# A change to a kernel

A Trainium2 kernel in raw Bass. Each change is traced through the code before it is run; then its result is given, and at the end why.

## The inputs

From the reference program:

~~~python
kernel_name = 'mk_adaln_d1_jaxref_r8_3aa023'
~~~

The reference program's inputs, by name, type and shape:

~~~text
L0_attn_x: float32 [4, 1024, 256]
L0_attn_Wk: float32 [256, 256]
L0_attn_bk: float32 [256]
L0_attn_Wv: float32 [256, 256]
L0_attn_bv: float32 [256]
L0_attn_Wr: float32 [256, 256]
L0_attn_br: float32 [256]
L0_attn_Wo: float32 [256, 256]
L0_attn_bo: float32 [256]
L0_attn_tmk: float32 [1, 1, 256]
L0_attn_tmv: float32 [1, 1, 256]
L0_attn_tmr: float32 [1, 1, 256]
L0_attn_time_decay: float32 [256]
L0_attn_time_first: float32 [256]
L0_ffn_gate_w: float32 [8, 256]
L0_ffn_Wg: float32 [8, 256, 64]
L0_ffn_Wu: float32 [8, 256, 64]
L0_ffn_Wd: float32 [8, 64, 256]
L0_ffn_sWg: float32 [256, 128]
L0_ffn_sWu: float32 [256, 128]
L0_ffn_sWd: float32 [128, 256]
L0_c: float32 [4, 256]
L0_wmod: float32 [256, 1536]
~~~

## The kernel

This version passes the check below. Parts that the changes do not touch are left out, as marked.

~~~python
from collections import namedtuple
from contextlib import ExitStack
import concourse.bass as bass
from concourse import mybir
ALU = mybir.AluOpType
ACT = mybir.ActivationFunctionType
AX = mybir.AxisListType
F32 = mybir.dt.float32
F32R = mybir.dt.float32r
P = 128
B, T, H = 4, 1024, 256
KH = H // P
CH = 512
TT = CH // P
NC = B * T // CH
E, M = 8, 64
NP = E * M // P
NB = NP + 1
EPS = 1e-5
START = -1e30
K, V, R, O = range(4)
EXP_SET = "natural_log_exp_and_others"
SILU_SET = "silu_and_others"
Chunk = namedtuple("Chunk", "n batch half")
def chunk(n):
    return Chunk(n, n // 2, n % 2)
def chunk_in_loop(i, offset):
    return Chunk(2 * i + offset, i + offset // 2, offset % 2)
def adaln_rwkv_moe(nc, x, Wk, bk, Wv, bv, Wr, br, Wo, bo, tmk, tmv, tmr, time_decay, time_first,
                   gate_w, Wg, Wu, Wd, sWg, sWu, sWd, cond, wmod, out):
    x_chunks = x.rearrange("b (g t p) h -> (b g) p t h", t=TT, p=P)
    out_chunks = out.rearrange("b (g t p) h -> (b g) p t h", t=TT, p=P)
    with ExitStack() as ctx:
        def sb(name, shape, dt=F32):
            return ctx.enter_context(nc.sbuf_tensor(name, shape, dt))
        def sem(name):
            return ctx.enter_context(nc.semaphore(name))
        ident = sb("ident", [P, P])
        ones_r = sb("ones_r", [P, P], F32R)
# ... lines 40 to 42 left out
        rows = sb("rows", [24, P])
        cols = sb("cols", [P, 24])
        condT = sb("condT", [P, 2 * B])
        decay = sb("decay", [P, KH])
        modc = sb("modc", [P, 4, KH, B])
        gb = sb("gb", [P, B, H])
        bo_b = sb("bo_b", [P, H])
# ... lines 50 to 52 left out
        bias_r = sb("bias_r", [P, B, H], F32R)
        WT = sb("WT", [P, 4, KH, H])
        WoG = sb("WoG", [P, B, KH, H])
# ... lines 56 to 62 left out
        x_in = [sb(f"x_in{h}", [P, TT, H]) for h in range(2)]
# ... lines 64 to 68 left out
        ev = sb("ev", [P, KH, CH])
# ... lines 70 to 80 left out
        wmod_sb = pool_x[:, :].rearrange("p (k q) -> p k q", k=KH)
        x1 = [pool_x[:, h * TT * H:(h + 1) * TT * H].rearrange("p (t h) -> p t h", t=TT) for h in range(2)]
# ... lines 83 to 89 left out
        ga = pool_a[:, NB * H:NB * H + B * H].rearrange("p (b h) -> p b h", b=B)
# ... lines 91 to 95 left out
        mm = [ctx.enter_context(nc.psum_tensor(f"mm{i}", [P, CH], F32)) for i in range(4)]
        yo = [ctx.enter_context(nc.psum_tensor(f"yo{i}", [P, CH], F32)) for i in range(2)]
        tp = ctx.enter_context(nc.psum_tensor("tp", [P, CH], F32))
        cb = ctx.enter_context(nc.psum_tensor("cb", [P, CH], F32))
# ... lines 100 to 115 left out
                self.h_done = sem(f"{name}_h_done")
        norm1, norm2 = Norm("n1"), Norm("n2")
        gabo = ga
        gmag = norm2.xn[:, :, :].rearrange("p (b g) h -> p b g h", b=2)
        rows_in, cond_in, sq_in, up_in, dn_in, bo_in, gw_in = (
            sem(n) for n in ("rows_in", "cond_in", "sq_in", "up_in", "dn_in", "bo_in", "gw_in"))
        consts_done, ident_done, sel_done = sem("consts_done"), sem("ident_done"), sem("sel_done")
        init_done = sem("init_done")
        cols_turned, cols_done, cond_done, decay_done, rest_done = (
            sem(n) for n in ("cols_turned", "cols_done", "cond_done", "decay_done", "rest_done"))
        modc_mm, modc_done, gates_mm, gates_step, gates_done = (
            sem(n) for n in ("modc_mm", "modc_done", "gates_mm", "gates_step", "gates_done"))
        bias_step, bias_done = sem("bias_step"), sem("bias_done")
        w_turned, wt_done, wog_done, gwt_done = (
            sem(n) for n in ("w_turned", "wt_done", "wog_done", "gwt_done"))
        up_hi_done, up_lo_done, wdg_done = sem("up_hi_done"), sem("up_lo_done"), sem("wdg_done")
# ... lines 132 to 136 left out
        kvr_done = sem("kvr_done")
# ... lines 138 to 175 left out
        ROUTE_STEPS = 19
        block = ctx.enter_context(nc.Block())
        def wait(eng, s, value):
            if not (isinstance(value, int) and value <= 0):
                eng.wait_ge(s, value)
        @block.sync
        def _(sp):
            def load(c, first=False):
                if not first:
                    wait(sp, x1_done, 2 * (c.n - 1))
                sp.dma_start(x_in[c.half][:, :, :], x_chunks[c.n]).then_inc(x_loaded[c.half], 16)
            def store(c):
                wait(sp, x2_done, 2 * (c.n + 1))
                sp.dma_start(out_chunks[c.n], x1[c.half][:, :, :]).then_inc(stored[c.half], 16)
            load(chunk(0), first=True)
            for h in range(2):
                sp.sem_inc(stored[h], 16)
            for kc in range(KH):
                sp.dma_start(wmod_sb[:, kc, :], wmod[kc * P:(kc + 1) * P, :]).then_inc(cond_in, 16)
            load(chunk(1), first=True)
            sp.dma_start(bo_b[:, :], bo.rearrange("(a h) -> a h", a=1).to_broadcast([P, H])
                         ).then_inc(bo_in, 16)
            for kc in range(KH):
                sp.dma_start(w_up[:, kc, 0, P:].rearrange("p (e m) -> p e m", m=M),
                             Wg[:, kc * P:(kc + 1) * P, :].rearrange("e p m -> p e m")).then_inc(up_in, 16)
                sp.dma_start(w_up[:, kc, 0, 0:P], sWg[kc * P:(kc + 1) * P, :]).then_inc(up_in, 16)
            sp.dma_start(w_dn[:, 1:, :], Wd.rearrange("(i e) m h -> (e m) i h", e=2)).then_inc(dn_in, 16)
            sp.dma_start(w_dn[:, 0, :], sWd).then_inc(dn_in, 16)
            load(chunk(2))
            with sp.Fori(0, 2) as i:
# ... lines 206 to 211 left out
            for h in range(2):
                sp.wait_ge(stored[h], 16 * (NC // 2 + 1))
        @block.gpsimd
        def _(pool):
            nc.gpsimd.memset(ident[:, :], 0.0).then_inc(consts_done, 1)
            nc.gpsimd.memset(sel_f[:, :, :], 0.0).then_inc(consts_done, 1)
            nc.gpsimd.memset(small[:, 0, :], EPS).then_inc(consts_done, 1)
            nc.gpsimd.memset(small[:, 1, :], -0.5).then_inc(consts_done, 1)
            nc.gpsimd.memset(small[:, 2, :], 0.0).then_inc(consts_done, 1)
            pool.wait_ge(consts_done, 5)
            nc.gpsimd.affine_select(out=ident[:, :], in_=ident[:, :], compare_op=ALU.not_equal, fill=1.0,
                                    base=0, pattern=[[-1, P]], channel_multiplier=1).then_inc(ident_done, 1)
            for part in range(2):
                pool.wait_ge(sel_done, part) if part else None
                nc.gpsimd.affine_select(
                    out=sel_f[:, :, :].rearrange("p i (e m) -> p i e m", m=M),
                    in_=sel_f[:, :, :].rearrange("p i (e m) -> p i e m", m=M),
                    compare_op=ALU.not_equal, fill=1.0, base=-E * part,
                    pattern=[[-2, NP], [-1, 2], [0, M]], channel_multiplier=1).then_inc(sel_done, 1)
            def rstd(norm, c):
                wait(pool, norm.mv_done, TT * (c.n + 1))
                wait(pool, norm.xn_done, TT * c.n)
                nc.gpsimd.tensor_tensor(norm.ve[:, :], norm.mv[:, :, 1], small[:, 0, :], ALU.add
                                        ).then_inc(norm.pool_step, 1)
                pool.wait_ge(norm.pool_step, 3 * c.n + 1)
                nc.gpsimd.tensor_tensor(norm.rstd[:, :], norm.ve[:, :], small[:, 1, :], ALU.pow
                                        ).then_inc(norm.pool_step, 1)
                pool.wait_ge(norm.pool_step, 3 * c.n + 2)
                nc.gpsimd.tensor_tensor(norm.mr[:, :], norm.mv[:, :, 0], norm.rstd[:, :], ALU.mult
                                        ).then_inc(norm.pool_step, 1)
                pool.wait_ge(norm.pool_step, 3 * c.n + 3)
                nc.gpsimd.tensor_tensor(norm.shift[:, :], small[:, 2, :], norm.mr[:, :], ALU.subtract
                                        ).then_inc(norm.rstd_done, 1)
            rstd(norm1, chunk(0))
            pool.wait_ge(up_hi_done, 4)
            for kc in range(KH):
                for gu in range(2):
                    nc.gpsimd.tensor_tensor(w_up_l[:, kc, gu, :], w_up[:, kc, gu, :],
                                            w_up_h[:, kc, gu, :].bitcast(F32), ALU.subtract
                                            ).then_inc(up_lo_done, 1)
            rstd(norm1, chunk(1))
            pool.wait_ge(dn_in, 32)
            pool.wait_ge(gates_step, 8 * B)
            for b in range(B):
                for e in range(NB):
                    nc.gpsimd.tensor_tensor(WdG[:, b, e, :], w_dn[:, e, :], gb[:, b, :], ALU.mult
                                            ).then_inc(wdg_done, 1)
            rstd(norm2, chunk(0))
            with pool.Fori(0, 3) as i:
                for offset in (1, 2):
                    rstd(norm1, chunk_in_loop(i, offset + 1))
# ... lines 263 to 265 left out
        def _(ac):
            def normalise(norm, src, c, pick_mod=True):
                wait(ac, norm.rstd_done, c.n + 1)
                wait(ac, norm.turned, KH * c.n)
                for t in range(TT):
                    nc.scalar.activation(norm.xn[:, t, :], src[:, t, :], ACT.Identity,
                                         bias=norm.shift[:, t:t + 1], scale=norm.rstd[:, t:t + 1]
                                         ).then_inc(norm.xn_done, 1)
                if pick_mod:
                    pick(norm, c)
            def pick(norm, c):
                if c.half == 0:
                    mod, first, done = (mod1, 0, mod1_done) if norm is norm1 else (mod2, 2, mod2_done)
                    nc.scalar.activation(mod[:, :, :], modc[:, first:first + 2, :, bass.ds(c.batch, 1)]
                                         .rearrange("p q k b -> p q (k b)"), ACT.Identity).then_inc(done, 1)
            def affine1(c, kc):
                ac.wait_ge(norm1.turned, KH * c.n + kc + 1)
                wait(ac, mixed_done, 3 * KH * c.n)
                ac.wait_ge(mod1_done, c.batch + 1)
                scale, shift = mod1[:, 1, kc:kc + 1], mod1[:, 0, kc:kc + 1]
                last = nc.scalar.activation(hT[c.half][:, kc, 1:CH + 1], tp[:, :], ACT.Identity,
                                            bias=shift, scale=scale)
                if c.half == 0:
                    last = nc.scalar.activation(hT[1][:, kc, 0:1], tp[:, CH - 1:CH], ACT.Identity,
                                                bias=shift, scale=scale)
                last.then_inc(norm1.h_done, 1)
            def affine2(c, kc):
                src = (tp, cb)[kc]
                ac.wait_ge(mod2_done, c.batch + 1)
                ac.wait_ge(norm2.turned, KH * c.n + kc + 1)
                scale, shift = mod2[:, 1, kc:kc + 1], mod2[:, 0, kc:kc + 1]
                nc.scalar.activation(h2_h[:, kc, :], src[:, :], ACT.Identity, bias=shift, scale=scale)
                nc.scalar.activation(h2[:, kc, :], src[:, :], ACT.Identity, bias=shift, scale=scale
                                     ).then_inc(norm2.h_done, 1)
            def add_bias(c, j):
                w, kc = divmod(j, KH)
                ac.wait_ge(kvr_mm, 3 * KH * c.n + j + 1)
                nc.scalar.activation(kvr[:, w, kc, :], mm[j % 4][:, :], ACT.Identity,
                                     bias=bias_cols[w][:, kc:kc + 1]).then_inc(kvr_done, 1)
            def part_mix(c, w):
                if w == 0:
                    wait(ac, kvr_mm, 3 * KH * c.n)
                for kc in range(KH):
                    if w == 0:
                        ac.wait_ge(norm1.h_done, KH * c.n + kc + 1)
                    nc.scalar.activation(mixed[:, w, kc, :], hT[c.half][:, kc, 0:CH], ACT.Identity,
                                         scale=rest[:, KH * w + kc:KH * w + kc + 1]).then_inc(part_mixed, 1)
            def state_exponentials(c):
                for n, j in enumerate((1, 0)):
                    ac.wait_ge(arg_done, 5 * c.n + 2 + n)
                    nc.scalar.activation(arg[:, j, :, :], arg[:, j, :, :], ACT.Exp).then_inc(exp_done, 1)
# ... lines 317 to 330 left out
            def tanh_r(c):
                ac.wait_ge(kvr_done, 3 * KH * (c.n + 1))
                nc.scalar.activation(sgm, sgm, ACT.Tanh, scale=0.5).then_inc(sgm_done, 1)
# ... lines 334 to 336 left out
            def project_and_scan(c, cur=None):
                add_bias(c, 0)
                add_bias(c, 1)
                if cur:
                    affine2(cur, 0)
                add_bias(c, 2)
                add_bias(c, 3)
                state_exponentials(c)
                if cur:
                    affine2(cur, 1)
                output_exponentials(c)
                add_bias(c, 4)
                add_bias(c, 5)
                if cur:
                    gap_exponential(cur)
                reciprocal_seed(c)
            def gap_exponential(c):
                ac.wait_ge(gap_done, c.n + 1)
                nc.scalar.activation(r1[:, 3, :], r1[:, 2, :], ACT.Exp).then_inc(gap_exp, 1)
# ... lines 356 to 382 left out
                    affine2(cur, 0)
                    affine2(cur, 1)
                    gap_exponential(cur)
            for r0, src in ((0, cond), (8, tmk), (10, tmv), (12, tmr), (14, bk), (16, bv), (18, br),
                            (20, time_decay), (22, time_first)):
                n = src.shape[0]
                ac.dma_start(rows[r0:r0 + n, :], src).then_inc(rows_in, 16)
            for w, src in enumerate((Wk, Wv, Wr, Wo)):
                ac.dma_start(w_nat[:, w, :, :], src.rearrange("(a p) h -> p a h", p=P)).then_inc(sq_in, 16)
            ac.dma_start(gw[:, :], gate_w).then_inc(gw_in, 16)
            for kc in range(KH):
                ac.dma_start(w_up[:, kc, 1, P:].rearrange("p (e m) -> p e m", m=M),
                             Wu[:, kc * P:(kc + 1) * P, :].rearrange("e p m -> p e m")).then_inc(up_in, 16)
                ac.dma_start(w_up[:, kc, 1, 0:P], sWu[kc * P:(kc + 1) * P, :]).then_inc(up_in, 16)
            nc.scalar.preload_act_table_set(SILU_SET)
            ac.wait_ge(cols_done, 1)
            nc.scalar.activation(condT[:, :], cols[:, 0:2 * B], ACT.Silu).then_inc(cond_done, 1)
            nc.scalar.preload_act_table_set(EXP_SET)
            nc.scalar.activation(decay[:, :], col["td"], ACT.Exp).then_inc(decay_done, 1)
            normalise(norm1, x_in[0], chunk(0), pick_mod=False)
            ac.wait_ge(modc_done, 4)
            pick(norm1, chunk(0))
            for kc in range(KH):
                affine1(chunk(0), kc)
            ac.wait_ge(rest_done, 1)
            for w in range(3):
                part_mix(chunk(0), w)
            for w in range(4):
                ac.wait_ge(w_turned, w + 1)
                nc.scalar.activation(WT[:, w, :, :], mm[w][:, :].rearrange("p (k h) -> p k h", k=KH),
                                     ACT.Identity, scale=-0.5 if w == O else 1.0).then_inc(wt_done, 1)
            ac.wait_ge(w_turned, 5)
            for dst in (gw_hl[:, :, 0:E], gwT[:, :, :]):
                nc.scalar.activation(dst, cb[:, 0:KH * E].rearrange("p (k e) -> p k e", k=KH),
                                     ACT.Identity).then_inc(gwt_done, 1)
            project_and_scan(chunk(0))
            ac.wait_ge(up_in, 8 * 16)
            for kc in range(KH):
                for gu in range(2):
                    nc.scalar.activation(w_up_h[:, kc, gu, :], w_up[:, kc, gu, :], ACT.Identity
                                         ).then_inc(up_hi_done, 1)
            step(None, chunk(0), chunk(1))
            with ac.Fori(0, 3) as i:
                for offset in (1, 2):
                    step(*(chunk_in_loop(i, offset + d) for d in (-1, 0, 1)))
# ... lines 428 to 434 left out
        def _(pe):
            def turn(norm, c, kc, dst):
                for t in range(TT):
                    last = nc.tensor.transpose(dst[:, t * P:(t + 1) * P], norm.xn[:, t, kc * P:(kc + 1) * P],
                                               ident[:, :])
                last.then_inc(norm.turned, 1)
            def turn1(c, kc, first=False):
                if kc == 0:
                    pe.wait_ge(norm1.xn_done, TT * (c.n + 1))
                    if not first:
                        pe.wait_ge(route_step, ROUTE_STEPS * (c.n - 2) + 1)
                else:
                    pe.wait_ge(norm1.h_done, KH * c.n + 1)
                turn(norm1, c, kc, tp)
# ... lines 449 to 452 left out
            def project(c, parts, first=False):
                for j in parts:
                    w, oc = divmod(j, KH)
                    if oc == 0:
                        pe.wait_ge(mixed_done, 3 * KH * c.n + KH * (w + 1))
                    if j >= 4:
                        pe.wait_ge(kvr_done, 3 * KH * c.n + j - 3)
                    elif not first:
                        if j % 2 == 0:
                            pe.wait_ge(silu_done, NB * (c.n - 2) + 4 + j // 2)
                        else:
                            pe.wait_ge(prod_done, NB * (c.n - 2) + 4 + j // 2)
                    for kc in range(KH):
                        last = nc.tensor.matmul(mm[j % 4][:, :], WT[:, w, kc, oc * P:(oc + 1) * P],
                                                mixed[:, w, kc, :], start=(kc == 0), stop=(kc == KH - 1))
                    last.then_inc(kvr_mm, 1)
            def output(c, tiles):
                pe.wait_ge(rw_done, c.n + 1)
                for t in tiles:
                    dst = yo[t // 2][:, (t % 2) * H:(t % 2 + 1) * H]
                    nc.tensor.matmul(dst, ones_r[:, :], bias_r[:, c.batch, :], start=True, stop=False)
                    for kc in range(KH):
                        last = nc.tensor.matmul(dst, rw[:, kc, t * P:(t + 1) * P], WoG[:, c.batch, kc, :],
                                                start=False, stop=(kc == KH - 1))
                last.then_inc(wo_mm, 1)
# ... lines 478 to 529 left out
            def step(prev, cur, nxt):
# ... lines 531 to 549 left out
                if prev:
                    up(prev, 8)
                    up(prev, 9)
                    if nxt:
                        pe.wait_ge(norm1.h_done, KH * (nxt.n + 1))
                    spread_comb(prev, 4)
                if nxt:
# ... lines 557 to 563 left out
                logits(cur)
                for t in range(1, TT):
                    down(prev, t)
            pe.wait_ge(ident_done, 1)
            pe.wait_ge(rows_in, 9 * 16)
            nc.tensor.transpose(mm[0][:, 0:24], rows[:, :], ident[0:24, 0:24]).then_inc(cols_turned, 1)
            pe.wait_ge(cond_done, 1)
            pe.wait_ge(cond_in, 2 * 16)
            for n, q in enumerate((0, 1, 3, 4)):
                for oc in range(KH):
                    for kc in range(KH):
                        at = (n * KH + oc) * B
                        last = nc.tensor.matmul(
                            mm[1][:, at:at + B], wmod_sb[:, kc, q * H + oc * P:q * H + (oc + 1) * P],
                            condT[:, :].rearrange("p (b k) -> p k b", k=KH)[:, kc, :],
                            start=(kc == 0), stop=(kc == KH - 1))
            last.then_inc(modc_mm, 1)
            pe.wait_ge(norm1.xn_done, TT)
            turn(norm1, chunk(0), 0, tp)
            pe.wait_ge(norm1.h_done, 1)
            turn(norm1, chunk(0), 1, tp)
            pe.wait_ge(sq_in, 4 * 16)
            pe.wait_ge(modc_done, 4)
            for w in range(4):
                for kc in range(KH):
                    for oc in range(KH):
                        last = nc.tensor.transpose(mm[w][:, kc * H + oc * P:kc * H + (oc + 1) * P],
                                                   w_nat[:, w, oc, kc * P:(kc + 1) * P], ident[:, :])
                last.then_inc(w_turned, 1)
            pe.wait_ge(gw_in, 16)
            for kc in range(KH):
                last = nc.tensor.transpose(cb[:, kc * E:(kc + 1) * E], gw[:, kc * P:(kc + 1) * P],
                                           ident[0:E, 0:E])
            last.then_inc(w_turned, 1)
            pe.wait_ge(wt_done, 4)
            pe.wait_ge(init_done, 1)
            project(chunk(0), range(6), first=True)
            for b in range(B):
                if b >= 2:
                    pe.wait_ge(gates_step, 8 * (b - 1))
                for g, q in enumerate((2, 5)):
                    for kc in range(KH):
                        last = nc.tensor.matmul(
                            yo[b % 2][:, g * H:(g + 1) * H],
                            condT[:, 2 * b + kc:2 * b + kc + 1].to_broadcast([P, P]),
                            wmod_sb[:, kc, q * H:(q + 1) * H], start=(kc == 0), stop=(kc == KH - 1))
                last.then_inc(gates_mm, 1)
            turn1(chunk(1), 0, first=True)
            turn1(chunk(1), 1)
            pe.wait_ge(bias_done, 2)
            pe.wait_ge(wog_done, B)
            output(chunk(0), (0, 1))
            output(chunk(0), (2, 3))
            pe.wait_ge(kvr_done, 3 * KH)
            project(chunk(1), range(4), first=True)
            turn2(chunk(0))
            project(chunk(1), range(4, 6))
            pe.wait_ge(gwt_done, 3)
# ... lines 622 to 638 left out
        def _(ve):
# ... lines 640 to 648 left out
            def stats1(c):
                stats(norm1, x_in[c.half], c, (x_loaded[c.half], 16 * (c.batch + 1)))
            def mix(c, w):
                for kc in range(KH):
                    ve.wait_ge(part_mixed, 3 * KH * c.n + KH * w + kc + 1)
                    nc.vector.scalar_tensor_tensor(
                        out=mixed[:, w, kc, :], in0=hT[c.half][:, kc, 1:CH + 1],
                        scalar=mix_cols[w][:, kc:kc + 1], in1=mixed[:, w, kc, :],
                        op0=ALU.mult, op1=ALU.add).then_inc(mixed_done, 1)
# ... lines 658 to 748 left out
            def route(c, n):
# ... lines 750 to 752 left out
                V = nc.vector
# ... lines 754 to 863 left out
            for e in range(E):
                nc.vector.memset(prio[:, :, e], float(E - e))
            nc.vector.memset(hT[0][:, :, 0:1], 0.0)
            nc.vector.memset(gmag[:, 0, 0, 0:P], 1.0).then_inc(bias_step, 1)
            nc.vector.memset(bias_r[:, :, :].bitcast(F32), 0.0).then_inc(bias_step, 1)
            ve.wait_ge(bias_step, 2)
            nc.vector.tensor_copy(ones_r[:, :], gmag[:, 0, 0, 0:P]).then_inc(bias_step, 1)
            ve.wait_ge(sel_done, 2)
            nc.vector.tensor_copy(sel[:, :, :], sel_f[:, :, :]).then_inc(init_done, 1)
            ve.wait_ge(cols_turned, 1)
            nc.vector.tensor_copy(cols[:, :], mm[0][:, 0:24]).then_inc(cols_done, 1)
            ve.wait_ge(cols_done, 1)
            nc.vector.tensor_scalar(rest[:, :], cols[:, 2 * B:2 * B + 3 * KH], -1.0, 1.0, ALU.mult, ALU.add
                                    ).then_inc(rest_done, 1)
            stats1(chunk(0))
            ve.wait_ge(modc_mm, 1)
            for n in range(4):
                nc.vector.tensor_scalar(modc[:, n, :, :],
                                        mm[1][:, n * KH * B:(n + 1) * KH * B].rearrange("p (k b) -> p k b", b=B),
                                        float(n % 2), None, ALU.add).then_inc(modc_done, 1)
            ve.wait_ge(decay_done, 1)
            nc.vector.tensor_scalar(decay[:, :], decay[:, :], -1.0, None, ALU.mult).then_inc(decay_done, 1)
            for w in range(3):
                mix(chunk(0), w)
            ve.wait_ge(decay_done, 2)
            scan_max(chunk(0))
            scan_bb(chunk(0))
            scan_aa(chunk(0))
            for n in range(5):
                out_sums(chunk(0), n)
            stats1(chunk(1))
            ve.wait_ge(bias_step, 3)
            for b in range(B):
                ve.wait_ge(gates_mm, b + 1)
                raw = yo[b % 2][:, :].rearrange("p (g h) -> p g h", g=2)
                for g, dst in enumerate((ga, gb)):
                    nc.vector.tensor_scalar(dst[:, b, :], raw[:, g, :], 0.0, 2.0, ALU.is_ge, ALU.mult
                                            ).then_inc(gates_step, 1)
                for g, dst in enumerate((ga, gb)):
                    ve.wait_ge(gates_step, 8 * b + g + 1)
                    nc.vector.scalar_tensor_tensor(out=gmag[:, b % 2, g, :], in0=dst[:, b, :], scalar=1.0,
                                                   in1=raw[:, g, :], op0=ALU.subtract, op1=ALU.mult
                                                   ).then_inc(gates_step, 1)
                for g in range(2):
                    ve.wait_ge(gates_step, 8 * b + g + 3)
                    nc.vector.tensor_scalar(gmag[:, b % 2, g, :], gmag[:, b % 2, g, :], 0.25, None, ALU.max
                                            ).then_inc(gates_step, 1)
                for g, dst in enumerate((ga, gb)):
                    ve.wait_ge(gates_step, 8 * b + g + 5)
                    nc.vector.scalar_tensor_tensor(out=dst[:, b, :], in0=dst[:, b, :], scalar=1.0,
                                                   in1=gmag[:, b % 2, g, :], op0=ALU.subtract, op1=ALU.mult
                                                   ).then_inc(gates_step, 1)
            ve.wait_ge(gates_step, 8 * B)
            ve.wait_ge(bo_in, 16)
            ve.wait_ge(wt_done, 4)
            for b in range(B):
                nc.vector.tensor_tensor(WoG[:, b, :, :], WT[:, O, :, :],
                                        ga[:, b, :].unsqueeze(1).to_broadcast([P, KH, H]), ALU.mult
                                        ).then_inc(wog_done, 1)
            ve.wait_ge(wog_done, B)
            nc.vector.tensor_tensor(gabo[:, :, :], ga[:, :, :], bo_b[:, :].unsqueeze(1).to_broadcast([P, B, H]),
                                    ALU.mult).then_inc(gates_done, 1)
            ve.wait_ge(gates_done, 1)
            nc.vector.tensor_copy(bias_r[0:1, :, :], gabo[0:1, :, :]).then_inc(bias_done, 1)
            nc.vector.tensor_copy(bias_r[32:33, :, :], gabo[32:33, :, :]).then_inc(bias_step, 1)
            ve.wait_ge(bias_step, 4)
            nc.vector.tensor_tensor(bias_r[32:33, :, :], gabo[32:33, :, :], bias_r[32:33, :, :].bitcast(F32),
                                    ALU.subtract).then_inc(bias_done, 1)
            for n in range(4):
                divide(chunk(0), n)
            mix(chunk(1), 0)
            mix(chunk(1), 1)
            ve.wait_ge(gwt_done, 2)
            nc.vector.tensor_tensor(gw_hl[:, :, E:2 * E], gwT[:, :, :], gw_hl[:, :, 0:E].bitcast(F32),
                                    ALU.subtract).then_inc(gwt_done, 1)
            residual1(chunk(0), 0)
            residual1(chunk(0), 1)
# ... lines 941 to 960 left out
                    weigh(last, e)
            for k in range(2):
                residual2(last, k)
_INS = ['L0_attn_x', 'L0_attn_Wk', 'L0_attn_bk', 'L0_attn_Wv', 'L0_attn_bv', 'L0_attn_Wr', 'L0_attn_br',
        'L0_attn_Wo', 'L0_attn_bo', 'L0_attn_tmk', 'L0_attn_tmv', 'L0_attn_tmr', 'L0_attn_time_decay',
        'L0_attn_time_first', 'L0_ffn_gate_w', 'L0_ffn_Wg', 'L0_ffn_Wu', 'L0_ffn_Wd', 'L0_ffn_sWg',
        'L0_ffn_sWu', 'L0_ffn_sWd', 'L0_c', 'L0_wmod']
_ROWS = {'L0_attn_bk', 'L0_attn_bv', 'L0_attn_br', 'L0_attn_tmk', 'L0_attn_tmv', 'L0_attn_tmr',
         'L0_attn_time_decay', 'L0_attn_time_first', 'L0_c'}
def kernel(**inputs):
    import numpy as _np
    import concourse.bacc as _bacc
    from concourse import mybir as _mybir
    from concourse.bass_utils import run_bass_kernel_spmd as _run
    nc = _bacc.Bacc("TRN2", target_bir_lowering=False, num_devices=1)
    arrays, args = {}, []
    for name in _INS:
        a = _np.ascontiguousarray(inputs[name])
        if name in _ROWS:
            a = a.reshape(-1, P)
        arrays[f"in_{name}_dram"] = a
        args.append(nc.dram_tensor(f"in_{name}_dram", a.shape, _mybir.dt.from_np(a.dtype), kind="ExternalInput").ap())
    out = nc.dram_tensor("out_0_dram", (B, T, H), F32, kind="ExternalOutput").ap()
# ... lines 984 to 987 left out
~~~

## The check

Each version is built for the chip and then run in the instruction-level simulator with its race detector on. The run must end, and the outputs must be finite and agree with the reference within bounds. A version can fail by a data race, a semaphore race, a deadlock, NaN or inf, wrong values, a read of memory that it has not written, or a refusal by the build. The simulator fills memory that was never written with NaN and refuses most reads of bytes that still belong to an earlier tile.

## Change 1, to the kernel above

~~~diff
--- before.py
+++ after.py
@@ -26,8 +26,7 @@
     return Chunk(n, n // 2, n % 2)
 def chunk_in_loop(i, offset):
     return Chunk(2 * i + offset, i + offset // 2, offset % 2)
-def adaln_rwkv_moe(nc, x, Wk, bk, Wv, bv, Wr, br, Wo, bo, tmk, tmv, tmr, time_decay, time_first,
-                   gate_w, Wg, Wu, Wd, sWg, sWu, sWd, cond, wmod, out):
+def adaln_rwkv_moe(nc, x, vectors, Wk, Wv, Wr, Wo, bo, gate_w, Wg, Wu, Wd, sWg, sWu, sWd, wmod, out):
     x_chunks = x.rearrange("b (g t p) h -> (b g) p t h", t=TT, p=P)
     out_chunks = out.rearrange("b (g t p) h -> (b g) p t h", t=TT, p=P)
     with ExitStack() as ctx:
@@ -116,16 +115,19 @@
                 self.h_done = sem(f"{name}_h_done")
         norm1, norm2 = Norm("n1"), Norm("n2")
         gabo = ga
-        gmag = norm2.xn[:, :, :].rearrange("p (b g) h -> p b g h", b=2)
-        rows_in, cond_in, sq_in, up_in, dn_in, bo_in, gw_in = (
-            sem(n) for n in ("rows_in", "cond_in", "sq_in", "up_in", "dn_in", "bo_in", "gw_in"))
+        gate_rows = norm2.xn[0:B, 0:2, :]
+        gate_size = norm2.xn[0:B, 2:4, :]
+        pick_row = ev[0:B, 0, :].rearrange("p (b n) -> p b n", n=P)
+        rows_in, wmod_in1, wmod_in2, sq_in, up_in, dn_in, bo_in, gw_in = (
+            sem(n) for n in ("rows_in", "wmod_in1", "wmod_in2", "sq_in", "up_in", "dn_in", "bo_in", "gw_in"))
         consts_done, ident_done, sel_done = sem("consts_done"), sem("ident_done"), sem("sel_done")
         init_done = sem("init_done")
         cols_turned, cols_done, cond_done, decay_done, rest_done = (
             sem(n) for n in ("cols_turned", "cols_done", "cond_done", "decay_done", "rest_done"))
-        modc_mm, modc_done, gates_mm, gates_step, gates_done = (
-            sem(n) for n in ("modc_mm", "modc_done", "gates_mm", "gates_step", "gates_done"))
-        bias_step, bias_done = sem("bias_step"), sem("bias_done")
+        modc_mm, modc_done, gates_mm, gates_step, gates_spread, gates_done = (
+            sem(n) for n in ("modc_mm", "modc_done", "gates_mm", "gates_step", "gates_spread", "gates_done"))
+        ones_step, bias_cleared, gabo_done, bias_round, bias_done = (
+            sem(n) for n in ("ones_step", "bias_cleared", "gabo_done", "bias_round", "bias_done"))
         w_turned, wt_done, wog_done, gwt_done = (
             sem(n) for n in ("w_turned", "wt_done", "wog_done", "gwt_done"))
         up_hi_done, up_lo_done, wdg_done = sem("up_hi_done"), sem("up_lo_done"), sem("wdg_done")
@@ -190,8 +192,8 @@
             load(chunk(0), first=True)
             for h in range(2):
                 sp.sem_inc(stored[h], 16)
-            for kc in range(KH):
-                sp.dma_start(wmod_sb[:, kc, :], wmod[kc * P:(kc + 1) * P, :]).then_inc(cond_in, 16)
+            for q, loaded in ((slice(0, 2 * H), wmod_in1), (slice(2 * H, 6 * H), wmod_in2)):
+                sp.dma_start(wmod_sb[:, :, q], wmod[:, q].rearrange("(k p) q -> p k q", p=P)).then_inc(loaded, 16)
             load(chunk(1), first=True)
             sp.dma_start(bo_b[:, :], bo.rearrange("(a h) -> a h", a=1).to_broadcast([P, H])
                          ).then_inc(bo_in, 16)
@@ -218,9 +220,13 @@
             nc.gpsimd.memset(small[:, 0, :], EPS).then_inc(consts_done, 1)
             nc.gpsimd.memset(small[:, 1, :], -0.5).then_inc(consts_done, 1)
             nc.gpsimd.memset(small[:, 2, :], 0.0).then_inc(consts_done, 1)
-            pool.wait_ge(consts_done, 5)
+            nc.gpsimd.memset(pick_row[:, :, :], 0.0).then_inc(consts_done, 1)
+            pool.wait_ge(consts_done, 6)
             nc.gpsimd.affine_select(out=ident[:, :], in_=ident[:, :], compare_op=ALU.not_equal, fill=1.0,
                                     base=0, pattern=[[-1, P]], channel_multiplier=1).then_inc(ident_done, 1)
+            nc.gpsimd.affine_select(out=pick_row[:, :, :], in_=pick_row[:, :, :], compare_op=ALU.not_equal,
+                                    fill=1.0, base=0, pattern=[[-1, B], [0, P]], channel_multiplier=1
+                                    ).then_inc(ident_done, 1)
             for part in range(2):
                 pool.wait_ge(sel_done, part) if part else None
                 nc.gpsimd.affine_select(
@@ -243,20 +249,35 @@
                 nc.gpsimd.tensor_tensor(norm.shift[:, :], small[:, 2, :], norm.mr[:, :], ALU.subtract
                                         ).then_inc(norm.rstd_done, 1)
             rstd(norm1, chunk(0))
+            pool.wait_ge(gates_done, 2 * B)
+            pool.wait_ge(wt_done, 4)
+            for b in range(B):
+                nc.gpsimd.tensor_tensor(WoG[:, b, :, :], WT[:, O, :, :],
+                                        ga[:, b, :].unsqueeze(1).to_broadcast([P, KH, H]), ALU.mult
+                                        ).then_inc(wog_done, 1)
+            pool.wait_ge(bo_in, 16)
+            pool.wait_ge(wog_done, B)
+            nc.gpsimd.tensor_tensor(gabo[0:33, :, :], ga[0:33, :, :],
+                                    bo_b[0:33, :].unsqueeze(1).to_broadcast([33, B, H]), ALU.mult
+                                    ).then_inc(gabo_done, 1)
+            pool.wait_ge(gabo_done, 1)
+            rstd(norm1, chunk(1))
+            pool.wait_ge(bias_round, 2)
+            nc.gpsimd.tensor_tensor(bias_r[32:33, :, :], gabo[32:33, :, :], bias_r[32:33, :, :].bitcast(F32),
+                                    ALU.subtract).then_inc(bias_done, 1)
+            pool.wait_ge(bias_done, 1)
             pool.wait_ge(up_hi_done, 4)
             for kc in range(KH):
                 for gu in range(2):
                     nc.gpsimd.tensor_tensor(w_up_l[:, kc, gu, :], w_up[:, kc, gu, :],
                                             w_up_h[:, kc, gu, :].bitcast(F32), ALU.subtract
                                             ).then_inc(up_lo_done, 1)
-            rstd(norm1, chunk(1))
+            rstd(norm2, chunk(0))
             pool.wait_ge(dn_in, 32)
-            pool.wait_ge(gates_step, 8 * B)
             for b in range(B):
                 for e in range(NB):
                     nc.gpsimd.tensor_tensor(WdG[:, b, e, :], w_dn[:, e, :], gb[:, b, :], ALU.mult
                                             ).then_inc(wdg_done, 1)
-            rstd(norm2, chunk(0))
             with pool.Fori(0, 3) as i:
                 for offset in (1, 2):
                     rstd(norm1, chunk_in_loop(i, offset + 1))
@@ -383,10 +404,7 @@
                     affine2(cur, 0)
                     affine2(cur, 1)
                     gap_exponential(cur)
-            for r0, src in ((0, cond), (8, tmk), (10, tmv), (12, tmr), (14, bk), (16, bv), (18, br),
-                            (20, time_decay), (22, time_first)):
-                n = src.shape[0]
-                ac.dma_start(rows[r0:r0 + n, :], src).then_inc(rows_in, 16)
+            ac.dma_start(rows[:, :], vectors).then_inc(rows_in, 16)
             for w, src in enumerate((Wk, Wv, Wr, Wo)):
                 ac.dma_start(w_nat[:, w, :, :], src.rearrange("(a p) h -> p a h", p=P)).then_inc(sq_in, 16)
             ac.dma_start(gw[:, :], gate_w).then_inc(gw_in, 16)
@@ -400,28 +418,50 @@
             nc.scalar.preload_act_table_set(EXP_SET)
             nc.scalar.activation(decay[:, :], col["td"], ACT.Exp).then_inc(decay_done, 1)
             normalise(norm1, x_in[0], chunk(0), pick_mod=False)
-            ac.wait_ge(modc_done, 4)
+            ac.wait_ge(modc_done, 2)
             pick(norm1, chunk(0))
             for kc in range(KH):
                 affine1(chunk(0), kc)
             ac.wait_ge(rest_done, 1)
             for w in range(3):
                 part_mix(chunk(0), w)
-            for w in range(4):
-                ac.wait_ge(w_turned, w + 1)
-                nc.scalar.activation(WT[:, w, :, :], mm[w][:, :].rearrange("p (k h) -> p k h", k=KH),
-                                     ACT.Identity, scale=-0.5 if w == O else 1.0).then_inc(wt_done, 1)
             ac.wait_ge(w_turned, 5)
             for dst in (gw_hl[:, :, 0:E], gwT[:, :, :]):
                 nc.scalar.activation(dst, cb[:, 0:KH * E].rearrange("p (k e) -> p k e", k=KH),
                                      ACT.Identity).then_inc(gwt_done, 1)
-            project_and_scan(chunk(0))
+            for b in range(B):
+                ac.wait_ge(gates_spread, b + 1)
+                for g, dst in enumerate((ga, gb)):
+                    nc.scalar.activation(dst[:, b, :], yo[b % 2][:, g * H:(g + 1) * H], ACT.Identity
+                                         ).then_inc(gates_done, 1)
+            for j in range(4):
+                add_bias(chunk(0), j)
+            state_exponentials(chunk(0))
+            output_exponentials(chunk(0))
+            add_bias(chunk(0), 4)
+            add_bias(chunk(0), 5)
+            normalise(norm1, x_in[1], chunk(1))
+            affine1(chunk(1), 0)
+            affine1(chunk(1), 1)
+            part_mix(chunk(1), 0)
+            reciprocal_seed(chunk(0))
+            ac.wait_ge(gabo_done, 1)
+            ac.wait_ge(bias_cleared, 1)
+            for r in (0, 32):
+                nc.scalar.activation(bias_r[r:r + 1, :, :], gabo[r:r + 1, :, :], ACT.Identity
+                                     ).then_inc(bias_round, 1)
+            nc.scalar.preload_act_table_set(SILU_SET)
+            tanh_r(chunk(0))
+            part_mix(chunk(1), 1)
+            part_mix(chunk(1), 2)
             ac.wait_ge(up_in, 8 * 16)
             for kc in range(KH):
                 for gu in range(2):
                     nc.scalar.activation(w_up_h[:, kc, gu, :], w_up[:, kc, gu, :], ACT.Identity
                                          ).then_inc(up_hi_done, 1)
-            step(None, chunk(0), chunk(1))
+            nc.scalar.preload_act_table_set(EXP_SET)
+            normalise(norm2, x1[0], chunk(0))
+            project_and_scan(chunk(1), chunk(0))
             with ac.Fori(0, 3) as i:
                 for offset in (1, 2):
                     step(*(chunk_in_loop(i, offset + d) for d in (-1, 0, 1)))
@@ -564,58 +604,71 @@
                 logits(cur)
                 for t in range(1, TT):
                     down(prev, t)
-            pe.wait_ge(ident_done, 1)
-            pe.wait_ge(rows_in, 9 * 16)
-            nc.tensor.transpose(mm[0][:, 0:24], rows[:, :], ident[0:24, 0:24]).then_inc(cols_turned, 1)
-            pe.wait_ge(cond_done, 1)
-            pe.wait_ge(cond_in, 2 * 16)
-            for n, q in enumerate((0, 1, 3, 4)):
-                for oc in range(KH):
-                    for kc in range(KH):
-                        at = (n * KH + oc) * B
-                        last = nc.tensor.matmul(
-                            mm[1][:, at:at + B], wmod_sb[:, kc, q * H + oc * P:q * H + (oc + 1) * P],
-                            condT[:, :].rearrange("p (b k) -> p k b", k=KH)[:, kc, :],
-                            start=(kc == 0), stop=(kc == KH - 1))
-            last.then_inc(modc_mm, 1)
-            pe.wait_ge(norm1.xn_done, TT)
-            turn(norm1, chunk(0), 0, tp)
-            pe.wait_ge(norm1.h_done, 1)
-            turn(norm1, chunk(0), 1, tp)
-            pe.wait_ge(sq_in, 4 * 16)
-            pe.wait_ge(modc_done, 4)
-            for w in range(4):
+            pe.wait_ge(ident_done, 2)
+            pe.wait_ge(rows_in, 16)
+            nc.tensor.transpose(yo[1][:, 0:24], rows[:, :], ident[0:24, 0:24]).then_inc(cols_turned, 1)
+            def turn_weights(w):
+                pe.wait_ge(sq_in, 4 * 16)
                 for kc in range(KH):
                     for oc in range(KH):
                         last = nc.tensor.transpose(mm[w][:, kc * H + oc * P:kc * H + (oc + 1) * P],
                                                    w_nat[:, w, oc, kc * P:(kc + 1) * P], ident[:, :])
                 last.then_inc(w_turned, 1)
+            def modulation(n, q):
+                for oc in range(KH):
+                    for kc in range(KH):
+                        at = (n * KH + oc) * B
+                        last = nc.tensor.matmul(
+                            cb[:, at:at + B], wmod_sb[:, kc, q * H + oc * P:q * H + (oc + 1) * P],
+                            condT[:, :].rearrange("p (b k) -> p k b", k=KH)[:, kc, :],
+                            start=(kc == 0), stop=(kc == KH - 1))
+                last.then_inc(modc_mm, 1)
+            pe.wait_ge(cond_done, 1)
+            pe.wait_ge(wmod_in1, 16)
+            modulation(0, 0)
+            modulation(1, 1)
+            pe.wait_ge(norm1.xn_done, TT)
+            turn(norm1, chunk(0), 0, tp)
+            turn_weights(K)
+            pe.wait_ge(norm1.h_done, 1)
+            turn(norm1, chunk(0), 1, tp)
+            for w in (V, R, O):
+                turn_weights(w)
+            pe.wait_ge(wmod_in2, 16)
+            pe.wait_ge(modc_done, 2)
+            modulation(2, 3)
+            modulation(3, 4)
+            for g, q in enumerate((2, 5)):
+                for kc in range(KH):
+                    last = nc.tensor.matmul(
+                        yo[0][0:B, g * H:(g + 1) * H],
+                        condT[:, :].rearrange("p (b k) -> p k b", k=KH)[:, kc, :],
+                        wmod_sb[:, kc, q * H:(q + 1) * H], start=(kc == 0), stop=(kc == KH - 1))
+            last.then_inc(gates_mm, 1)
             pe.wait_ge(gw_in, 16)
+            pe.wait_ge(modc_done, 4)
             for kc in range(KH):
                 last = nc.tensor.transpose(cb[:, kc * E:(kc + 1) * E], gw[:, kc * P:(kc + 1) * P],
                                            ident[0:E, 0:E])
             last.then_inc(w_turned, 1)
+            pe.wait_ge(gates_step, 4)
+            for b in range(B):
+                if b >= 2:
+                    pe.wait_ge(gates_done, 2 * (b - 1))
+                nc.tensor.matmul(yo[b % 2][:, :], pick_row[:, b, :],
+                                 gate_rows.rearrange("p g h -> p (g h)"), start=True, stop=True
+                                 ).then_inc(gates_spread, 1)
             pe.wait_ge(wt_done, 4)
             pe.wait_ge(init_done, 1)
             project(chunk(0), range(6), first=True)
-            for b in range(B):
-                if b >= 2:
-                    pe.wait_ge(gates_step, 8 * (b - 1))
-                for g, q in enumerate((2, 5)):
-                    for kc in range(KH):
-                        last = nc.tensor.matmul(
-                            yo[b % 2][:, g * H:(g + 1) * H],
-                            condT[:, 2 * b + kc:2 * b + kc + 1].to_broadcast([P, P]),
-                            wmod_sb[:, kc, q * H:(q + 1) * H], start=(kc == 0), stop=(kc == KH - 1))
-                last.then_inc(gates_mm, 1)
             turn1(chunk(1), 0, first=True)
             turn1(chunk(1), 1)
-            pe.wait_ge(bias_done, 2)
-            pe.wait_ge(wog_done, B)
+            pe.wait_ge(kvr_done, 3 * KH)
+            project(chunk(1), range(2), first=True)
+            pe.wait_ge(bias_done, 1)
             output(chunk(0), (0, 1))
             output(chunk(0), (2, 3))
-            pe.wait_ge(kvr_done, 3 * KH)
-            project(chunk(1), range(4), first=True)
+            project(chunk(1), range(2, 4), first=True)
             turn2(chunk(0))
             project(chunk(1), range(4, 6))
             pe.wait_ge(gwt_done, 3)
@@ -864,74 +917,57 @@
             for e in range(E):
                 nc.vector.memset(prio[:, :, e], float(E - e))
             nc.vector.memset(hT[0][:, :, 0:1], 0.0)
-            nc.vector.memset(gmag[:, 0, 0, 0:P], 1.0).then_inc(bias_step, 1)
-            nc.vector.memset(bias_r[:, :, :].bitcast(F32), 0.0).then_inc(bias_step, 1)
-            ve.wait_ge(bias_step, 2)
-            nc.vector.tensor_copy(ones_r[:, :], gmag[:, 0, 0, 0:P]).then_inc(bias_step, 1)
+            nc.vector.memset(bias_r[:, :, :].bitcast(F32), 0.0).then_inc(bias_cleared, 1)
+            nc.vector.memset(norm2.xn[:, 3, 0:P], 1.0).then_inc(ones_step, 1)
+            ve.wait_ge(ones_step, 1)
+            nc.vector.tensor_copy(ones_r[:, :], norm2.xn[:, 3, 0:P]).then_inc(ones_step, 1)
             ve.wait_ge(sel_done, 2)
             nc.vector.tensor_copy(sel[:, :, :], sel_f[:, :, :]).then_inc(init_done, 1)
             ve.wait_ge(cols_turned, 1)
-            nc.vector.tensor_copy(cols[:, :], mm[0][:, 0:24]).then_inc(cols_done, 1)
+            nc.vector.tensor_copy(cols[:, :], yo[1][:, 0:24]).then_inc(cols_done, 1)
             ve.wait_ge(cols_done, 1)
             nc.vector.tensor_scalar(rest[:, :], cols[:, 2 * B:2 * B + 3 * KH], -1.0, 1.0, ALU.mult, ALU.add
                                     ).then_inc(rest_done, 1)
             stats1(chunk(0))
-            ve.wait_ge(modc_mm, 1)
-            for n in range(4):
+            def modulation_out(n):
+                ve.wait_ge(modc_mm, n // 2 * 2 + 2)
                 nc.vector.tensor_scalar(modc[:, n, :, :],
-                                        mm[1][:, n * KH * B:(n + 1) * KH * B].rearrange("p (k b) -> p k b", b=B),
+                                        cb[:, n * KH * B:(n + 1) * KH * B].rearrange("p (k b) -> p k b", b=B),
                                         float(n % 2), None, ALU.add).then_inc(modc_done, 1)
+            modulation_out(0)
+            modulation_out(1)
             ve.wait_ge(decay_done, 1)
             nc.vector.tensor_scalar(decay[:, :], decay[:, :], -1.0, None, ALU.mult).then_inc(decay_done, 1)
+            for w in range(4):
+                ve.wait_ge(w_turned, w + 1)
+                nc.vector.tensor_scalar(WT[:, w, :, :], mm[w][:, :].rearrange("p (k h) -> p k h", k=KH),
+                                        -0.5 if w == O else 1.0, None, ALU.mult).then_inc(wt_done, 1)
+            modulation_out(2)
+            modulation_out(3)
+            raw = yo[0][0:B, :].rearrange("p (g h) -> p g h", g=2)
+            ve.wait_ge(gates_mm, 1)
+            ve.wait_ge(ones_step, 2)
+            nc.vector.tensor_scalar(gate_rows, raw, 0.0, 2.0, ALU.is_ge, ALU.mult).then_inc(gates_step, 1)
+            ve.wait_ge(gates_step, 1)
+            nc.vector.scalar_tensor_tensor(out=gate_size, in0=gate_rows, scalar=1.0, in1=raw,
+                                           op0=ALU.subtract, op1=ALU.mult).then_inc(gates_step, 1)
+            ve.wait_ge(gates_step, 2)
+            nc.vector.tensor_scalar(gate_size, gate_size, 0.25, None, ALU.max).then_inc(gates_step, 1)
+            ve.wait_ge(gates_step, 3)
+            nc.vector.scalar_tensor_tensor(out=gate_rows, in0=gate_rows, scalar=1.0, in1=gate_size,
+                                           op0=ALU.subtract, op1=ALU.mult).then_inc(gates_step, 1)
             for w in range(3):
                 mix(chunk(0), w)
+            stats1(chunk(1))
             ve.wait_ge(decay_done, 2)
             scan_max(chunk(0))
             scan_bb(chunk(0))
             scan_aa(chunk(0))
             for n in range(5):
                 out_sums(chunk(0), n)
-            stats1(chunk(1))
-            ve.wait_ge(bias_step, 3)
-            for b in range(B):
-                ve.wait_ge(gates_mm, b + 1)
-                raw = yo[b % 2][:, :].rearrange("p (g h) -> p g h", g=2)
-                for g, dst in enumerate((ga, gb)):
-                    nc.vector.tensor_scalar(dst[:, b, :], raw[:, g, :], 0.0, 2.0, ALU.is_ge, ALU.mult
-                                            ).then_inc(gates_step, 1)
-                for g, dst in enumerate((ga, gb)):
-                    ve.wait_ge(gates_step, 8 * b + g + 1)
-                    nc.vector.scalar_tensor_tensor(out=gmag[:, b % 2, g, :], in0=dst[:, b, :], scalar=1.0,
-                                                   in1=raw[:, g, :], op0=ALU.subtract, op1=ALU.mult
-                                                   ).then_inc(gates_step, 1)
-                for g in range(2):
-                    ve.wait_ge(gates_step, 8 * b + g + 3)
-                    nc.vector.tensor_scalar(gmag[:, b % 2, g, :], gmag[:, b % 2, g, :], 0.25, None, ALU.max
-                                            ).then_inc(gates_step, 1)
-                for g, dst in enumerate((ga, gb)):
-                    ve.wait_ge(gates_step, 8 * b + g + 5)
-                    nc.vector.scalar_tensor_tensor(out=dst[:, b, :], in0=dst[:, b, :], scalar=1.0,
-                                                   in1=gmag[:, b % 2, g, :], op0=ALU.subtract, op1=ALU.mult
-                                                   ).then_inc(gates_step, 1)
-            ve.wait_ge(gates_step, 8 * B)
-            ve.wait_ge(bo_in, 16)
-            ve.wait_ge(wt_done, 4)
-            for b in range(B):
-                nc.vector.tensor_tensor(WoG[:, b, :, :], WT[:, O, :, :],
-                                        ga[:, b, :].unsqueeze(1).to_broadcast([P, KH, H]), ALU.mult
-                                        ).then_inc(wog_done, 1)
-            ve.wait_ge(wog_done, B)
-            nc.vector.tensor_tensor(gabo[:, :, :], ga[:, :, :], bo_b[:, :].unsqueeze(1).to_broadcast([P, B, H]),
-                                    ALU.mult).then_inc(gates_done, 1)
-            ve.wait_ge(gates_done, 1)
-            nc.vector.tensor_copy(bias_r[0:1, :, :], gabo[0:1, :, :]).then_inc(bias_done, 1)
-            nc.vector.tensor_copy(bias_r[32:33, :, :], gabo[32:33, :, :]).then_inc(bias_step, 1)
-            ve.wait_ge(bias_step, 4)
-            nc.vector.tensor_tensor(bias_r[32:33, :, :], gabo[32:33, :, :], bias_r[32:33, :, :].bitcast(F32),
-                                    ALU.subtract).then_inc(bias_done, 1)
+            mix(chunk(1), 0)
             for n in range(4):
                 divide(chunk(0), n)
-            mix(chunk(1), 0)
             mix(chunk(1), 1)
             ve.wait_ge(gwt_done, 2)
             nc.vector.tensor_tensor(gw_hl[:, :, E:2 * E], gwT[:, :, :], gw_hl[:, :, 0:E].bitcast(F32),
@@ -961,23 +997,22 @@
                     weigh(last, e)
             for k in range(2):
                 residual2(last, k)
-_INS = ['L0_attn_x', 'L0_attn_Wk', 'L0_attn_bk', 'L0_attn_Wv', 'L0_attn_bv', 'L0_attn_Wr', 'L0_attn_br',
-        'L0_attn_Wo', 'L0_attn_bo', 'L0_attn_tmk', 'L0_attn_tmv', 'L0_attn_tmr', 'L0_attn_time_decay',
-        'L0_attn_time_first', 'L0_ffn_gate_w', 'L0_ffn_Wg', 'L0_ffn_Wu', 'L0_ffn_Wd', 'L0_ffn_sWg',
-        'L0_ffn_sWu', 'L0_ffn_sWd', 'L0_c', 'L0_wmod']
-_ROWS = {'L0_attn_bk', 'L0_attn_bv', 'L0_attn_br', 'L0_attn_tmk', 'L0_attn_tmv', 'L0_attn_tmr',
-         'L0_attn_time_decay', 'L0_attn_time_first', 'L0_c'}
+_INS = ['L0_attn_Wk', 'L0_attn_Wv', 'L0_attn_Wr', 'L0_attn_Wo', 'L0_attn_bo', 'L0_ffn_gate_w', 'L0_ffn_Wg',
+        'L0_ffn_Wu', 'L0_ffn_Wd', 'L0_ffn_sWg', 'L0_ffn_sWu', 'L0_ffn_sWd', 'L0_wmod']
+_ROWS = ['L0_c', 'L0_attn_tmk', 'L0_attn_tmv', 'L0_attn_tmr', 'L0_attn_bk', 'L0_attn_bv', 'L0_attn_br',
+         'L0_attn_time_decay', 'L0_attn_time_first']
 def kernel(**inputs):
     import numpy as _np
     import concourse.bacc as _bacc
     from concourse import mybir as _mybir
     from concourse.bass_utils import run_bass_kernel_spmd as _run
     nc = _bacc.Bacc("TRN2", target_bir_lowering=False, num_devices=1)
+    given = {'L0_attn_x': inputs['L0_attn_x'],
+             'vectors': _np.concatenate([_np.asarray(inputs[name]).reshape(-1, P) for name in _ROWS])}
+    given.update((name, inputs[name]) for name in _INS)
     arrays, args = {}, []
-    for name in _INS:
-        a = _np.ascontiguousarray(inputs[name])
-        if name in _ROWS:
-            a = a.reshape(-1, P)
+    for name, value in given.items():
+        a = _np.ascontiguousarray(value)
         arrays[f"in_{name}_dram"] = a
         args.append(nc.dram_tensor(f"in_{name}_dram", a.shape, _mybir.dt.from_np(a.dtype), kind="ExternalInput").ap())
     out = nc.dram_tensor("out_0_dram", (B, T, H), F32, kind="ExternalOutput").ap()
~~~

### Trace

1. The diff in order.
 - Signature: nine vector inputs become `vectors`.
 - Names: `gate_rows`/`gate_size` on `norm2.xn[0:4]`, `pick_row` on `ev[0:4, 0, :]`; semaphores `wmod_in1/2`, `gates_spread`, `ones_step`, `bias_cleared`, `gabo_done`, `bias_round`; `cond_in`, `bias_step` go.
 - SP: `wmod` in two column DMAs.
 - Pool: a sixth memset, a second affine_select, WoG, gabo and the bias remainder; `rstd(norm1, chunk(1))` moves up; WdG goes behind `rstd(norm2, chunk(0))`.
 - ACT: one rows DMA; WT copies leave; gate evacuation enters; `step(None, 0, 1)` is written out.
 - PE: cols to `yo[1]`, modulation to `cb` in two halves, gates as four rows then spread, chunk 1 projection split.
 - DVE: WT copies, four-row gates, `stats1(chunk(1))` earlier; host list.

2. Do the packed rows line up? `_ROWS` gives c 8 rows, tm* 2+2+2, biases 2+2+2, decay and first 2+2: 24 rows at offsets 0, 8, 10, 12, 14, 16, 18, 20, 22, the old placement. `given` runs x, vectors, Wk, Wv, Wr, Wo, bo, gate_w, Wg, Wu, Wd, sWg, sWu, sWd, wmod, matching the signature. One DMA adds 16, and PE waits 16.

3. Are the wmod halves enough? Columns 0:512 hold q=0,1, and `modulation(0, 0)` and `(1, 1)` follow `wmod_in1` 16. Columns 512:1536 hold q=2..5, read only after `wmod_in2` 16. Each semaphore has one DMA.

4. Constants: `consts_done` reaches 6 before either select. `pick_row` uses channel − b, so the 1.0 lies at partition b for block b. Both selects add 1, and PE waits `ident_done` 2. Then `out[m, n] = gate_rows[b, n]`, the row wanted. 4×128 floats are exactly one 512-wide row of `ev`.

5. Can `ev` be overwritten before the spread has read it? Its later writers are partly unseen. The spread matmuls precede `project(chunk(0))` on PE, and the Trainium skill states that matmuls start and complete in program order; any writer behind `kvr_mm`/`kvr_done` is therefore ordered.

6. Bank `cb`: modulation n=0,1 fills columns 0–15, `modc_mm` 2. DVE waits `n // 2 * 2 + 2` = 2 and raises `modc_done` to 2; PE waits 2 before n=2,3 (columns 16–31). DVE waits 4, then `modc_done` 4 precedes the gw transposes. No PE write meets a DVE read. Each oc group closes before the next start clears the bank's bits, so the PSUM rule in the Trainium skill is kept.

7. Does `pick(norm1)` at `modc_done` 2 have its data? It reads `modc[:, 0:2]`: yes. The norm2 pick reads 2:4; ACT passed `w_turned` 5 earlier, and PE issues that transpose behind `modc_done` 4.

8. Banks `yo`. Cols in `yo[1]` are copied by DVE; `cols_done` leads to `cond_done`, which PE waits for. Gates land in `yo[0][0:4]`; DVE reads them in gates steps 1 and 2, and PE waits `gates_step` 4 before spread b=0. b=2 waits `gates_done` 2 and b=3 waits 4: the earlier occupant has been evacuated. `output(chunk(0))` waits `bias_done` 1, behind Pool's `gates_done` 8. Ordered.

9. Scratch in `norm2.xn`: ones lie in row 3, `gate_size` covers rows 2–3. DVE waits `ones_step` 2 before the first gates step, and each step waits for its predecessor. ACT rewrites xn in `normalise(norm2, ...)` only after `gates_spread` 4. The arithmetic (sign ±1, magnitude, max 0.25, product) is the old one on four rows, with one PSUM input per instruction.

10. WT moves to DVE: waits `w_turned` 1..4, `wt_done` to 4. PE waits 4 before projecting into the same `mm` banks, Pool waits 4 before WoG. PE's weight turns need no DVE step later than `modc_done` 2, which precedes the copies. No cycle.

11. Bias chain. Pool: `gates_done` 8, WoG ×4, `wog_done` 4, in-place gabo on 33 partitions, `gabo_done`. ACT waits that and `bias_cleared`, writes rows 0 and 32, `bias_round` 2. Pool subtracts row 32, `bias_done` 1. PE dropped its `wog_done` wait and its 2 became 1; is WoG complete? Pool waits `wog_done` 4 ahead of producing `bias_done`, so yes. The ones copy is ahead of `gates_step`. Operands are SBUF only, legal for Pool.

12. Deadlock over chunk 1? DVE does `stats1(chunk(1))` before scans; Pool's `rstd(norm1, chunk(1))` follows gabo, whose needs are early. ACT normalises after `add_bias` 5; `turn1` needs `xn_done` 8; `affine1` needs `turned` 3 then 4 and `mixed_done` 6. `part_mix(chunk(1), 0)` needs `kvr_mm` 6. DVE `mix(chunk(1), 0)` stands before divide, and ACT reaches that part_mix before `reciprocal_seed`. PE's j=0,1 need `mixed_done` 8; j=2,3 need 10 and come after output, as does `mix(chunk(1), 1)` after divide. ACT's wait on `gabo_done` needs Pool and what gabo needs, which is early. It drains, as far as printed.

13. Reuse of `mm` by chunk 1: `kvr_done` 6 is waited for first, so `first=True` leaves no unread bank.

14. WdG now comes after `rstd(norm2, chunk(0))`. Could a chunk 0 FFN write reuse the bytes of `w_dn` or `ga` in `pool_a` earlier? Formerly that rstd ordered everything behind WdG. Now WdG signals `wdg_done` itself, and Pool's next rstd is `rstd(norm1, chunk(2))` in the loop, which ACT's normalise of the next chunk waits for. Where silu and its neighbours write, and the other views on `pool_a`, are left out; this stays open, with no printed line showing a conflict. PE's down waits are unseen as well.

15. The gate spread also writes `ga` earlier, before chunk 0's scan. Other tenants of those bytes are unseen.

16. ACT tables: Exp work follows EXP_SET, tanh follows SILU_SET, and EXP_SET returns before `project_and_scan(chunk(1), chunk(0))`. Identity is filler. The set's content for Tanh is not stated by the Trainium skill.

17. Weighing: every printed count and bank hand-over closes. The riskiest new access is the spread into `yo`, closed by `pe.wait_ge(gates_step, 4)` and `pe.wait_ge(gates_done, 2 * (b - 1))`. The remaining doubt is a data race through `pool_a` aliases after the moves of WdG and `ga`. The forecast is a pass.

Verdict before the run: it passes the check (chance of passing: 71 in 100).

### Result

The version passed the check.

## Why change 1 passed

A near version failed with a semaphore race:

~~~text
SemaphoreRace: PE (I-839) waits for semaphore $115 cond_in >= 16, which can be met by SP (I-55) (incremented it to 16) and also by SP (I-56) (incremented it to 32): on hardware the wait may pass after either.
~~~

From that version to this one (the hunks that bear on the fault; 2 others are left out):

~~~diff
--- before.py
+++ after.py
@@ -119,6 +119,6 @@
         gate_size = norm2.xn[0:B, 2:4, :]
         pick_row = ev[0:B, 0, :].rearrange("p (b n) -> p b n", n=P)
-        rows_in, cond_in, sq_in, up_in, dn_in, bo_in, gw_in = (
-            sem(n) for n in ("rows_in", "cond_in", "sq_in", "up_in", "dn_in", "bo_in", "gw_in"))
+        rows_in, wmod_in1, wmod_in2, sq_in, up_in, dn_in, bo_in, gw_in = (
+            sem(n) for n in ("rows_in", "wmod_in1", "wmod_in2", "sq_in", "up_in", "dn_in", "bo_in", "gw_in"))
         consts_done, ident_done, sel_done = sem("consts_done"), sem("ident_done"), sem("sel_done")
         init_done = sem("init_done")
@@ -193,6 +193,6 @@
             for h in range(2):
                 sp.sem_inc(stored[h], 16)
-            for q in (slice(0, 2 * H), slice(2 * H, 6 * H)):
-                sp.dma_start(wmod_sb[:, :, q], wmod[:, q].rearrange("(k p) q -> p k q", p=P)).then_inc(cond_in, 16)
+            for q, loaded in ((slice(0, 2 * H), wmod_in1), (slice(2 * H, 6 * H), wmod_in2)):
+                sp.dma_start(wmod_sb[:, :, q], wmod[:, q].rearrange("(k p) q -> p k q", p=P)).then_inc(loaded, 16)
             load(chunk(1), first=True)
             sp.dma_start(bo_b[:, :], bo.rearrange("(a h) -> a h", a=1).to_broadcast([P, H])
@@ -623,5 +625,5 @@
                 last.then_inc(modc_mm, 1)
             pe.wait_ge(cond_done, 1)
-            pe.wait_ge(cond_in, 16)
+            pe.wait_ge(wmod_in1, 16)
             modulation(0, 0)
             modulation(1, 1)
@@ -633,5 +635,6 @@
             for w in (V, R, O):
                 turn_weights(w)
-            pe.wait_ge(cond_in, 2 * 16)
+            pe.wait_ge(wmod_in2, 16)
+            pe.wait_ge(modc_done, 2)
             modulation(2, 3)
             modulation(3, 4)
~~~

The easiest break was the split of the `wmod` load. The passing kernel let both DMAs add 16 to `cond_in` and waited only for the full `2 * 16`, so one total could meet the wait. This change starts `modulation(0, 0)` and `modulation(1, 1)` on the first 512 of the 1536 columns alone.

In the near version both parts still counted on `cond_in`, and PE waited `pe.wait_ge(cond_in, 16)`. The message names that wait and two SP increments, to 16 and to 32: the two `wmod` DMAs of the printed loop, each with `.then_inc(cond_in, 16)`. The Trainium skill's DMA page gives the chip side: with two DMAs in flight on one semaphore, early engine completions of the second can fill the count before the first has landed.

Here each DMA has its own semaphore: `pe.wait_ge(wmod_in1, 16)` covers columns 0:512, `pe.wait_ge(wmod_in2, 16)` covers 512:1536. Each wait is for its DMA's full 16.

The rule comes from the message, and the skill page supports it. The other line that differs in the printed hunks, `pe.wait_ge(modc_done, 2)`, and the two hunks left out have no failing run of their own shown.

The trace in hindsight. The forecast was right. Step 3 decided it: "Each semaphore has one DMA" is the property the near version lacked. Step 6 recounts correctly: `modc_mm` 2 then 4, columns 0–15 then 16–31. Step 11 holds: `wog_done` 4 precedes `bias_done` 1 on Pool.

Step 12 is terse in "Pool's `rstd(norm1, chunk(1))` follows gabo, whose needs are early": gabo needs `gates_done` 8, which ACT reaches after all four spreads, but ahead of its first `add_bias` of chunk 0, so the step holds.

Steps 14 and 15 left the `pool_a` tenants open on left-out lines, and step 16 the Tanh set; the pass settles the `pool_a` tenants for the simulator only. Steps 5 and 12 also lean on unseen scan, divide and `ev` code.

To carry over. When a load is split so that a consumer can start on its first part, check that each partial wait has a semaphore which only that part's DMA increments, or on which every increment that the wait does not count is ordered after the wait or after the increments that it counts, and that it waits for the full 16 of each DMA that it counts.
